# A change to a kernel

A Trainium2 kernel in Tile for eight cores. Each change is traced through the code before it is run; then its result is given, and at the end why.

## The inputs

From the reference program:

~~~python
kernel_name = 'mk_hybrid_d1_jaxref_r4_7e269e'
~~~

The reference program's inputs, by name, type and shape, before any split over the cores:

~~~text
L0_attn_a_x: bfloat16 [2, 2048, 256]
L0_attn_a_W_attn: bfloat16 [256, 768]
L0_attn_a_W_proj: bfloat16 [256, 256]
L0_attn_b_Wq: bfloat16 [256, 256]
L0_attn_b_bq: bfloat16 [256]
L0_attn_b_Wk: bfloat16 [256, 256]
L0_attn_b_bk: bfloat16 [256]
L0_attn_b_Wv: bfloat16 [256, 256]
L0_attn_b_bv: bfloat16 [256]
L0_attn_b_Wo: bfloat16 [256, 256]
L0_attn_b_bo: bfloat16 [256]
L0_attn_b_gamma: bfloat16 [256]
L0_attn_b_beta: bfloat16 [256]
L0_ffn_w1: bfloat16 [1024, 256]
L0_ffn_b1: bfloat16 [1024]
L0_ffn_w2: bfloat16 [256, 1024]
L0_ffn_b2: bfloat16 [256]
~~~

## The kernel

This version passes the check below. Parts that the changes do not touch are left out, as marked.

~~~python
import numpy as np
from concourse import bass, mybir
ALU = mybir.AluOpType
ACTF = mybir.ActivationFunctionType
AX = mybir.AxisListType
BF = mybir.dt.bfloat16
F32 = mybir.dt.float32
I32 = mybir.dt.int32
ALL = [list(range(8))]
EPS = 1e-5
SAFE = 1e30
NEG = -1e30
BACKLOG = 1.2
LAG = 1
def input_shard_spec():
    every = ("core_a", "core_b", "hbm")
    group = ("core_b", "hbm")
    return {
        "L0_attn_b_Wq": (None, group),
        "L0_attn_b_Wk": (None, group),
        "L0_attn_b_Wv": (None, group),
        "L0_attn_b_bq": (group,),
# ... lines 23 to 27 left out
def _decay_table():
    nums = np.linspace(0.0, 1.0, 512 - 16 + 1, dtype=np.float32)
    vals = 1.0 - np.power(nums, np.float32(1.0 / np.e))
    vals = np.concatenate([np.ones(15, np.float32), vals]).astype(np.float32)
    dist = np.arange(640)[None, :] - np.arange(128)[:, None]
    return np.where(dist >= 0, vals[np.clip(dist, 0, 511)], 0.0)
def _bf16(a):
    import ml_dtypes
    return np.ascontiguousarray(a.astype(ml_dtypes.bfloat16))
class Layer:
    pass
def kernel(tc, ins, outs):
    nc = tc.nc
    out = outs[0]
    x = ins["L0_attn_a_x"]
    key = np.arange(128)[:, None]
    qry = np.arange(128)[None, :]
    d_decay = nc.inline_tensor(_bf16(_decay_table()), name="c_decay")
    consts = np.concatenate(
# ... lines 47 to 55 left out
    d_consts = nc.inline_tensor(_bf16(consts), name="c_masks")
    pads = np.isin(np.arange(128) % 32, (16, 17)).astype(np.float32)[:, None]
    d_padk = nc.inline_tensor(pads, name="c_padk")
    with (
        tc.sbuf_pool(name="const", bufs=1) as cp,
        tc.sbuf_pool(name="big", bufs=1) as bp,
        tc.sbuf_pool(name="work", bufs=3) as wp,
        tc.sbuf_pool(name="probs", bufs=6) as pp,
        tc.psum_pool(name="ps_s", bufs=3) as ps_s,
        tc.psum_pool(name="ps_acc", bufs=1) as ps_acc,
        tc.psum_pool(name="ps_m", bufs=1) as ps_m,
    ):
        free_s = [True]
        mbank = ps_m.tile([128, 2, 256], F32, name="mbank")
        turn = [0]
        def mtile(shape, dt, name):
            if free_s[0]:
                return ps_s.tile(shape, dt, name=name, tag="s")
            turn[0] ^= 1
            a = mbank[0 : shape[0], turn[0], :]
            if dt is BF:
                a = a.bitcast(BF)
            a = a[:, 0 : int(np.prod(shape[1:]))]
            if len(shape) == 2:
                return a
            names = "abc"[: len(shape) - 1]
            return a.rearrange(
                f"p ({' '.join(names)}) -> p {' '.join(names)}",
                **{k: v for k, v in zip(names, shape[1:])},
            )
        pid = nc.sync.partition_id()
        x_own = cp.tile([128, 4, 256], BF, name="x_own")
# ... lines 88 to 93 left out
        for b in range(2):
            nc.sync.dma_start(
                out=x_own[64 * b : 64 * b + 64, 0, :], in_=xsrc[b][:, 0, :]
            )
        cst = cp.tile([128, 640], BF, name="cst")
        nc.scalar.dma_start(out=cst[:], in_=d_consts[:, :])
        decay2 = cp.tile([128, 512], BF, name="decay2")
# ... lines 101 to 103 left out
        padk = cp.tile([128, 1], F32, name="padk")
        nc.scalar.dma_start(out=padk[:], in_=d_padk[:, :])
        A, B = Layer(), Layer()
        A.name, B.name = "A", "B"
        grp = pid % 4
        A.wc = cp.tile([128, 2, 3, 64], BF, name="wcA")
# ... lines 110 to 114 left out
        for b in range(2):
            nc.sync.dma_start(
                out=x_own[64 * b : 64 * b + 64, 1:4, :], in_=xsrc[b][:, 1:4, :]
            )
        decay = cp.tile([128, 640], BF, name="decay")
# ... lines 120 to 122 left out
        w1s = cp.tile([128, 256], BF, name="w1s")
        nc.sync.dma_start(out=w1s[:], in_=ins["L0_ffn_w1"][:, :])
        w2s = cp.tile([128, 256], BF, name="w2s")
# ... lines 126 to 130 left out
        mhalf = cp.tile([128, 4], F32, name="mhalf")
        onesden = cp.tile([128, 32], BF, name="onesden")
        ones = cp.tile([128, 128], BF, name="ones")
        chk = cp.tile([128, 8], F32, name="chk")
        brow = cp.tile([128, 1536], BF, name="brow")
        yt = cp.tile([128, 16, 32], BF, name="yt")
        for L in (A, B):
            L.wqk = cp.tile([128, 2, 2, 4, 32], BF, name="wqk" + L.name)
            L.bias = cp.tile([128, 2], F32, name="bias" + L.name)
            L.qT = bp.tile([128, 2048], BF, name="qT" + L.name)
            L.kT = bp.tile([128, 2048], BF, name="kT" + L.name)
            L.v = bp.tile([128, 16, 4, 32], BF, name="v" + L.name)
            L.wo = cp.tile([128, 4, 256], BF, name="wo" + L.name)
        def cleared():
            nc.vector.memset(mhalf[:], -0.5)
            nc.gpsimd.memset(brow[:], 0.0)
            nc.gpsimd.memset(A.wo[:], 0.0)
            nc.gpsimd.memset(B.wo[:], 0.0)
            nc.vector.memset(A.wqk[:], 0.0)
            nc.vector.memset(onesden[:, 0:16], 0.0)
            nc.vector.memset(onesden[:, 16:32], 1.0)
            nc.vector.memset(A.bias[:, 0:1], 0.0)
            nc.vector.memset(A.v[:], 0.0)
            nc.vector.memset(ones[:], 1.0)
            nc.vector.memset(B.wqk[:], 0.0)
            nc.vector.memset(B.v[:], 1.0)
            nc.vector.memset(yt[:], 0.0)
        def padded_weights(L):
            for s in range(2):
                nc.vector.tensor_copy(
                    L.wqk[:, :, s, :, 0:16],
                    L.wc[:, :, s, :].rearrange("p a (h i) -> p a h i", h=4),
                )
        def stats_of(xs):
            n = len(xs)
            st = wp.tile([128, 4, 6], F32, name="st", bufs=4)
            mv = wp.tile([128, 4, 2], F32, name="mv", bufs=4)
            for i, v in enumerate(xs):
                nc.vector.bn_stats(st[:, i, :], v)
                nc.vector.bn_aggr(mv[:, i, :], st[:, i, :])
            r = wp.tile([128, 4], F32, name="rstd", bufs=4)
            ve = wp.tile([128, 4], F32, name="vareps", bufs=4)
            nc.vector.tensor_scalar(ve[:, 0:n], mv[:, 0:n, 1], EPS, None, op0=ALU.add)
            nc.gpsimd.tensor_tensor(r[:, 0:n], ve[:, 0:n], mhalf[:, 0:n], op=ALU.pow)
            return mv, r
        def normed(v, mv, r, i, dt=BF):
            z = wp.tile([128, 256], dt, name="z" + ("" if dt is BF else "f"))
            nc.vector.tensor_scalar(
                z[:], v, mv[:, i, 0:1], r[:, i : i + 1], op0=ALU.subtract, op1=ALU.mult
            )
            return z
        def transposed(zs):
            pt = mtile([128, len(zs), 2, 128], BF, "pt")
            for i, z in enumerate(zs):
                for a in range(2):
                    nc.tensor.transpose(pt[:, i, a, :], z[:, a * 128 : a * 128 + 128], ident)
            return pt
        def pause(t):
            if not free_s[0]:
                yield t
        def packed(zs, pt, evac=None):
            zv = zs.rearrange("p (b g) a t -> p b g a t", b=2)
            for b in range(2):
                src = pt[:, :, 64 * b : 64 * b + 64]
                if evac == "act" or b == 1 and evac == "both":
                    nc.scalar.copy(zv[:, b, 0], src)
                else:
                    nc.vector.tensor_copy(zv[:, b, 0], src)
            for b in range(2):
                (nc.gpsimd if evac == "act" else nc.vector).tensor_copy(
                    zv[:, b, 1:4].rearrange("p g a t -> p g (a t)"),
                    zv[:, b, 0:1]
                    .rearrange("p g a t -> p g (a t)")
                    .broadcast_to([128, 3, 128]),
                )
        def send_z(xs, tag):
            n = len(xs)
            mv, r = stats_of(xs)
            zs = bp.tile([128, n, 8, 2, 64], BF, name="zs" + tag, tag=f"zs{n}{tag[0]}")
            zr = bp.tile([128, n, 2, 8, 64], BF, name="zr" + tag, tag=f"zr{n}{tag[0]}")
            yield 0.45 * n + 0.9
            z = [normed(v, mv, r, i) for i, v in enumerate(xs)]
            yield 0.35 * n + 0.2
            for i in range(n):
                yield (
                    lambda: transposed([z[i]]),
                    lambda pt: packed(zs[:, i], pt[:, 0]),
                )
            with tc.collective(replica_groups=ALL, shared_outs=[zr[:]], sems=1) as cc:
                inc = 0
                for i in range(n):
                    inc += cc.remote_dma_broadcast_einops(
                        zr[:, i],
                        zs[:, i],
                        remote_sem=cc.sems[0],
                        rearrange="R p S a t -> S p a R t",
                    )
                cc.wait_inc(cc.sems[0], inc, acquire=[zr[:]])
            return zr
        def qkv(L, zr, i, j, first=False):
            w = 512 if first else 256
            def product(s, o):
                ps = mtile([128, w], F32, "psqk")
                for a in range(2):
                    nc.tensor.matmul(
                        ps[:],
                        lhsT=L.wqk[:, a, s].rearrange("p h i -> p (h i)"),
                        rhs=zr[:, i, a, o // 64 : (o + w) // 64],
                        start=a == 0,
                        stop=a == 1,
                    )
                return ps
            def biased(s, o, ps):
                d = (L.qT, L.kT)[s][:, j * 512 + o : j * 512 + o + w]
                if s == 0 and (first or L is A and j < 3):
                    nc.scalar.activation(
                        d, ps[:], ACTF.Identity, bias=L.bias[:, s : s + 1], scale=1.0
                    )
                else:
                    nc.vector.tensor_scalar(d, ps[:], L.bias[:, s : s + 1], None, op0=ALU.add)
            def values():
                pv = mtile([128, 4, 64], F32, "psv")
                for t in range(4):
                    for a in range(2):
                        nc.tensor.matmul(
                            pv[:, t, :],
                            lhsT=zr[:, i, a, 2 * t : 2 * t + 2, :].rearrange("p r t -> p (r t)"),
                            rhs=L.wc[:, a, 2, :],
                            start=a == 0,
                            stop=a == 1,
                        )
                return pv
            def kept(pv):
                o = L.v[:, 4 * j : 4 * j + 4, :, 0:16]
                src = pv[:].rearrange("p t (h i) -> p t h i", h=4)
                if L is A:
                    nc.vector.tensor_copy(o, src)
                else:
                    nc.vector.tensor_tensor(
                        o,
                        src,
                        bv_bc[:]
                        .rearrange("p (o h i) -> p o h i", o=1, h=4)
                        .broadcast_to([128, 4, 4, 16]),
                        op=ALU.add,
                    )
            for o in range(0, 512, w):
                for s in range(2):
                    yield lambda: product(s, o), lambda ps: biased(s, o, ps)
            yield values, kept
        def finish(acc, y, chk):
            T = wp.tile([128, 16, 32], F32, name="T", bufs=2)
            nc.vector.transpose(T[:].rearrange("p c i -> p (c i)"), acc)
            rec = wp.tile([128, 16], F32, name="rec")
            nc.vector.reciprocal(rec[:], T[:, :, 16])
            nc.vector.tensor_tensor(
                yt[:, :, 0:16],
                T[:, :, 0:16],
                rec[:].rearrange("p (c o) -> p c o", o=1).broadcast_to([128, 16, 16]),
                op=ALU.mult,
            )
            nc.vector.transpose(y[:], yt[:].rearrange("p c i -> p (c i)"))
            both = wp.tile([128, 16], F32, name="both")
            nc.vector.scalar_tensor_tensor(
                both[:], T[:, :, 16], 1.0, rec[:], op0=ALU.mult, op1=ALU.add, accum_out=chk
            )
        class Chunk:
            def __init__(self, L, qc, chk):
                self.L, self.qc, self.chk = L, qc, chk
                self.y = bp.tile([128, 512], BF, name=f"y{L.name}{qc}")
                d = 4 * qc
                tiles = [[k] for k in range(d)] + [[d], [d + 1, d + 3], [d + 2]]
                heavy = [t for t in tiles if t[0] >= d - 4 * (L is A)]
                light = [t for t in tiles if t not in heavy]
                order = sorted(
# ... lines 306 to 308 left out
                self.units = [Unit(self, t) for _, t in order]
                self.units[0].first = self.units[-1].last = True
                assert self.units[0].segs[0].off == 0
        class Seg:
            pass
        class Unit:
            def __init__(self, c, kts):
                self.c, self.segs, self.w = c, [], 0
                self.first = self.last = False
                q0 = 4 * c.qc
                for kt in kts:
# ... lines 320 to 324 left out
                    g.band, g.o = 0, 0
                    if c.L is A and kt >= q0 - 4:
                        g.o = 0 if g.diag else (q0 - kt) * 128
                        g.band = g.w if g.diag else min(512, 640 - g.o)
                    self.w += g.w
                    self.segs.append(g)
                self.diag = self.segs[0].diag
                self.band = sum(g.band for g in self.segs)
                self.S, self.P, self.PD = [None, None], [None, None], [None, None]
            def scores(self):
                L, c = self.c.L, self.c
                for p in range(2):
                    self.S[p] = ps_s.tile([128, 2, 512], F32, name="S", tag="s")
                for g in self.segs:
                    for h in range(4):
                        nc.tensor.matmul(
                            self.S[h // 2][:, h % 2, g.pos : g.pos + g.w],
                            lhsT=L.kT[32 * h : 32 * h + 32, g.kt * 128 : g.kt * 128 + 128],
                            rhs=L.qT[32 * h : 32 * h + 32, c.qc * 512 + g.off : c.qc * 512 + 512],
                            start=True,
                            stop=not (g.diag and L is A),
                        )
                    if g.diag and L is A:
                        for h in range(4):
                            nc.tensor.matmul(
                                self.S[h // 2][:, h % 2, g.pos : g.pos + 128],
                                lhsT=ident,
                                rhs=neg_kq,
                                start=False,
                                stop=True,
                            )
            def exp(self, p):
                w, n = self.w, self.band
                now[0] += 0.07 + w * 2 * 0.82e-3
                P = self.P[p] = pp.tile([128, 2, 512], BF, name="P")
                nc.scalar.activation(P[:, :, 0:w], self.S[p][:, :, 0:w], ACTF.Exp, scale=0.25)
                if self.diag and self.c.L is B:
                    busy(0.07 + 0.14 * len(self.segs))
                    for g in self.segs:
                        m = P[:, :, g.pos : g.pos + 128]
                        nc.vector.tensor_tensor(m, m, tri2, op=ALU.mult)
                if n:
                    busy(0.05 + n * 2 * 0.55e-3)
                    PD = self.PD[p] = pp.tile([128, 2, 512], BF, name="PD")
                    t = decay2 if len(self.segs) == 2 else decay[:, self.segs[0].o :]
                    nc.vector.tensor_tensor(
                        PD[:, :, 0:n],
                        P[:, :, 0:n],
                        t[:, 0:n].rearrange("p (o q) -> p o q", o=1).broadcast_to([128, 2, n]),
                        op=ALU.mult,
                    )
            def weigh(self):
                L, c = self.c.L, self.c
                if self.first:
                    c.acc = ps_acc.tile([128, 512], F32, name="acc", tag="acc")
                for g in self.segs:
                    last = self.last and g is self.segs[-1]
                    for h in range(4):
                        nc.tensor.matmul(
                            c.acc[32 * h : 32 * h + 32, g.off : 512],
                            lhsT=onesden[:] if L is A else L.v[:, g.kt, h, :],
                            rhs=self.P[h // 2][:, h % 2, g.pos : g.pos + g.w],
                            start=self.first,
                            stop=last and not g.band,
                            skip_group_check=True,
                        )
                    if g.band:
                        for h in range(4):
                            nc.tensor.matmul(
                                c.acc[32 * h : 32 * h + 32, g.off : g.off + g.band],
                                lhsT=L.v[:, g.kt, h, :],
                                rhs=self.PD[h // 2][:, h % 2, g.pos : g.pos + g.band],
                                start=False,
                                stop=last,
                                skip_group_check=True,
                            )
                if self.last:
                    busy(2.1)
                    finish(c.acc[:], c.y, c.chk)
        def shift_by_max(L, qc):
            for t in range(4):
                q0 = qc * 512 + t * 128
                M = wp.tile([128, 4, 32], BF, name="M", bufs=1)
                nc.vector.memset(M[:], 0.0)
                for h in range(4):
                    nb = q0 // 512 + 1
                    mx = wp.tile([128, 4], F32, name="mx", bufs=1)
                    for kb in range(nb):
                        w = min(512, q0 + 128 - kb * 512)
                        S = mtile([128, 512], F32, "Sm")
# ... lines 415 to 421 left out
                        T = wp.tile([128, 512], F32, name="Tm", bufs=1)
# ... lines 423 to 433 left out
                    m = wp.tile([128, 1], F32, name="m1", bufs=1)
# ... lines 435 to 452 left out
        def redo(c):
            L = c.L
            shift_by_max(L, c.qc)
            acc = wp.tile([128, 512], F32, name="acc_redo", bufs=1)
            nc.vector.memset(acc[:], 0.0)
            for u in [g for u in c.units for g in u.segs]:
                w, kt = u.w, u.kt
                P = wp.tile([128, 4, 512], BF, name="P_redo", bufs=1)
                for h in range(4):
                    S = mtile([128, 512], F32, "S_redo")
# ... lines 463 to 484 left out
                if u.band:
                    n = u.band
                    PD = wp.tile([128, 4, 512], BF, name="PD_redo", bufs=1)
# ... lines 488 to 507 left out
            c2 = wp.tile([128, 1], F32, name="c2", bufs=1)
            finish(acc[:], c.y, c2[:])
        def send_y(chunks, tag):
            n = len(chunks)
            yr = bp.tile([128, 8, n, 64], BF, name="yr" + tag, tag=f"yr{n}")
            with tc.collective(replica_groups=ALL, shared_outs=[yr[:]], sems=1) as cc:
                inc = 0
                for i, c in enumerate(chunks):
# ... lines 516 to 520 left out
                    )
                cc.wait_inc(cc.sems[0], inc, acquire=[yr[:]])
            return yr
        def project(L, yr, i):
# ... lines 525 to 546 left out
        def hidden(z_t, R0, n, bias):
            ph = mtile([128, n, 128], F32, "ph")
            for q in range(n):
                R = R0 + q
# ... lines 551 to 567 left out
        def front(L, chunks, hp, tag, last=False):
# ... lines 569 to 572 left out
            for i, c in enumerate(chunks):
                c.xa = bp.tile([128, 256], F32, name=f"xa_{c.qc}", tag=f"xa_{c.qc}")
# ... lines 575 to 584 left out
                else:
                    t = wp.tile([128, 256], F32, name="yo")
# ... lines 587 to 592 left out
                u = wp.tile([128, 256], F32, name="yn")
# ... lines 594 to 603 left out
            zt = wp.tile([128, 2, 2, 128], BF, name="zt", bufs=2)
# ... lines 605 to 616 left out
            for i in range(n):
                for R in range(0, 8, 2):
                    yield (
                        lambda: hidden(zt[:, i], R, 2, False),
                        lambda ph: nc.vector.tensor_tensor(
# ... lines 622 to 625 left out
                            .broadcast_to([128, 2, 128]),
                            op=ALU.add,
                        ),
                    )
        def gelu(hp, n, tag):
            yield from pause(0.5)
            hT = bp.tile([128, n, 8, 128], BF, name="hT" + tag, tag=f"hT{n}")
            nc.scalar.activation(
                hT[:].rearrange("p n r t -> p (n r t)"),
                hp.rearrange("p n r t -> p (n r t)"),
                ACTF.Gelu,
            )
            now[0] += 2.56 + 0.85 * n
            return hT
        def back(chunks, outs_, hT):
            def product(i):
                po = mtile([128, 256], F32, "po")
                nc.tensor.matmul(
                    po[:], lhsT=ones[:], rhs=brow[:, 1024:1280], start=True, stop=False
                )
                for R in range(8):
                    nc.tensor.matmul(
                        po[:],
                        lhsT=hT[:, i, R, :],
                        rhs=wT[:, :, 256 + 32 * R : 256 + 32 * R + 32],
                        start=False,
                        stop=R == 7,
                    )
                return po
            for i, c in enumerate(chunks):
                yield (
                    lambda: product(i),
                    lambda po: nc.vector.tensor_tensor(outs_[i], c.xa[:], po[:], op=ALU.add),
                )
        def hidden_rows(n, tag):
            return bp.tile([128, n, 8, 128], BF, name="hp" + tag, tag=f"hp{n}")
        def end_a(chunks, hp, tag, last=False):
            for c in chunks:
                c.x2 = bp.tile([128, 256], F32, name=f"x2_{c.qc}", tag=f"x2_{c.qc}")
                c.x2b = bp.tile([128, 256], F32, name=f"x2b_{c.qc}", tag=f"x2b_{c.qc}")
            hT = hp if last else (yield from gelu(hp, len(chunks), "A" + tag))
            yield from back(chunks, [c.x2[:] for c in chunks], hT)
            zr = yield from send_z([c.x2[:] for c in chunks], "B" + tag)
            for c in chunks:
                nc.gpsimd.tensor_tensor(c.x2b[:], c.x2[:], bet[:], op=ALU.add)
            yield from pause(1.7 + 0.75 * len(chunks))
            while not have_b:
                yield 0.5
            for i, c in enumerate(chunks):
                yield from qkv(B, zr, i, c.qc)
                ready.add(c.qc)
        def end_b(chunks, hp, tag, flags=False, last=False):
            n = len(chunks)
            w = 258 if flags else 256
            x4 = bp.tile([128, n, w], BF, name="x4" + tag, tag=f"x4{n}")
            og = bp.tile([128, 8, n, w], BF, name="og" + tag, tag=f"og{n}")
            if flags:
                ok = wp.tile([128, 8], BF, name="ok", bufs=1)
                nc.vector.tensor_scalar(ok[:], chk[:], SAFE, None, op0=ALU.is_lt)
                with nc.allow_low_precision("counts up to eight"):
                    nc.vector.tensor_reduce(
                        x4[:, 0, 256:257], ok[:], axis=AX.X, op=ALU.add
                    )
                nc.vector.memset(x4[:, 0, 257:258], 0.0)
            hT = hp if last else (yield from gelu(hp, n, "B" + tag))
            yield from back(chunks, [x4[:, i, 0:256] for i in range(n)], hT)
            yield from pause(0.5)
            with tc.collective(replica_groups=ALL, shared_outs=[og[:]], sems=1) as cc:
                inc = 0
                for i in range(n):
                    inc += cc.remote_dma_broadcast_einops(
                        og[:, :, i], x4[:, i, :], remote_sem=cc.sems[0], repeat="R p f -> S p R f"
                    )
                cc.wait_inc(cc.sems[0], inc, acquire=[og[:]])
            for i, c in enumerate(chunks):
                j = c.qc
                for b in range(2):
                    eng = nc.scalar if free_s[0] and b == 1 else nc.sync
                    eng.dma_start(
                        out=out[b, j * 512 : j * 512 + 512, :].rearrange(
# ... lines 706 to 708 left out
                    )
            return og
        def signs(w, tag):
            lt = wp.tile([128, 256], BF, name="lt" + tag, bufs=1)
            nc.vector.tensor_scalar(lt[:], w[:], 0.0, None, op0=ALU.is_lt)
            sg = wp.tile([128, 256], BF, name="sg" + tag, bufs=1)
            nc.vector.scalar_tensor_tensor(
                sg[:], w[:], 0.0, lt[:], op0=ALU.is_gt, op1=ALU.subtract
            )
            return sg
        def abs_sum(w, tag):
            al = wp.tile([128, 1], F32, name="al" + tag, bufs=1)
            nc.vector.tensor_reduce(
                al[:], w[:], axis=AX.X, op=ALU.add, apply_absolute_value=True
            )
            return al
        def run(gen):
            while True:
                try:
                    got = next(gen)
                    if isinstance(got, tuple):
                        got[1](got[0]())
                except StopIteration as e:
                    return e.value
        ENG = {
            mybir.EngineType.PE,
            mybir.EngineType.Activation,
            mybir.EngineType.DVE,
        }
        zrA = [
            bp.tile([128, 1, 2, 8, 64], BF, name=f"zrA{j}", tag=f"zrA{j}") for j in range(4)
        ]
        def early(j, mv, r, i, evac):
            z = normed(x_own[:, j, :], mv, r, i)
            pt = transposed([z])
            zs = bp.tile([128, 1, 8, 2, 64], BF, name=f"zsA{j}", tag=f"zsA{j}")
            packed(zs[:, 0], pt[:, 0], evac)
            return zs
        def exchanged(js, zss):
            with tc.collective(
                replica_groups=ALL, shared_outs=[zrA[j][:] for j in js], sems=1
            ) as cc:
                inc = 0
                for j, zs in zip(js, zss):
                    inc += cc.remote_dma_broadcast_einops(
                        zrA[j][:, 0],
                        zs[:, 0],
                        remote_sem=cc.sems[0],
                        rearrange="R p S a t -> S p a R t",
                    )
                cc.wait_inc(cc.sems[0], inc, acquire=[zrA[j][:] for j in js])
        with tc.manual_schedule(engines=ENG):
            cleared()
            mv0, r0 = stats_of([x_own[:, 0, :]])
            nc.vector.tensor_copy(A.bias[:, 1:2], padk[:])
            padded_weights(A)
            zs0 = early(0, mv0, r0, 0, "both")
            exchanged([0], [zs0])
            mv1, r1 = stats_of([x_own[:, 1, :]])
            zs1 = early(1, mv1, r1, 0, "both")
            exchanged([1], [zs1])
            mv2, r2 = stats_of([x_own[:, j, :] for j in (2, 3)])
            first = qkv(A, zrA[0], 0, 0, first=True)
            for _ in range(2):
                fill, empty = next(first)
                empty(fill())
        for n, o, c in (
            ("L0_ffn_b1", 0, 1024),
            ("L0_ffn_b2", 1024, 256),
            ("L0_attn_b_bo", 1280, 256),
        ):
            nc.sync.dma_start(
                out=brow[0:1, o : o + c], in_=ins[n].rearrange("(o c) -> o c", o=1)
            )
        for L, n in ((A, "L0_attn_a_W_proj"), (B, "L0_attn_b_Wo")):
            w = ins[n].rearrange("(g h i) d -> h i g d", g=4, h=4)
            for h in range(4):
                nc.sync.dma_start(out=L.wo[32 * h : 32 * h + 16, :, :], in_=w[h])
        B.wc = cp.tile([128, 2, 3, 64], BF, name="wcB")
        for s, n in enumerate(("q", "k", "v")):
            nc.sync.dma_start(
                out=B.wc[:, :, s, :],
                in_=ins["L0_attn_b_W" + n].rearrange("(a p) c -> p a c", p=128),
            )
        b_small = cp.tile([128, 2], BF, name="b_small")
        for s, n in enumerate(("q", "k")):
            bv = ins["L0_attn_b_b" + n].rearrange("(h i o) -> h i o", h=4, o=1)
# ... lines 796 to 799 left out
        bv_bc = cp.tile([128, 64], BF, name="bv_bc")
        gam = cp.tile([128, 256], BF, name="gam")
        bet = cp.tile([128, 256], BF, name="bet")
# ... lines 803 to 807 left out
        wT = cp.tile([128, 8, 512], BF, name="wT")
        b1T = cp.tile([128, 8], F32, name="b1T")
        def ffn_weights():
            wsend = cp.tile([128, 512], BF, name="wsend")
            al2 = abs_sum(w2s, "2")
            parts = wp.tile([128, 4], BF, name="parts", bufs=1)
            rest = wp.tile([128, 2], F32, name="rest", bufs=1)
# ... lines 815 to 822 left out
            alpha2 = wp.tile([128, 1], F32, name="alpha2", bufs=1)
            def folded():
                ps = mtile([128, 4], F32, "ps_al")
                for k in range(3):
                    nc.tensor.matmul(
                        ps[:, 0:1],
                        lhsT=fold,
                        rhs=parts[:, k : k + 1],
                        start=k == 0,
                        stop=k == 2,
                    )
                return ps
            yield folded, lambda ps: nc.vector.tensor_copy(alpha2[:], ps[:, 0:1])
            al1 = abs_sum(w1s, "1")
            nc.vector.tensor_scalar(al1[:], al1[:], 1.0 / 256, None, op0=ALU.mult)
            s1 = signs(w1s, "1")
            nc.vector.tensor_scalar(s1[:], s1[:], al1[:, 0:1], None, op0=ALU.mult)
            yield 1.0
            yield (
                lambda: transposed([s1]),
                lambda p1: nc.vector.tensor_copy(
                    wsend[:, 0:256].rearrange("p (a c) -> p a c", a=2), p1[:, 0]
                ),
            )
            s2 = signs(w2s, "2")
            nc.vector.tensor_scalar(s2[:], s2[:], alpha2[:, 0:1], None, op0=ALU.mult)
            yield 1.0
            yield (
                lambda: transposed([s2]),
                lambda p2: nc.vector.tensor_copy(
                    wsend[:, 256:512].rearrange("p (q a d) -> p a q d", q=4, a=2),
                    p2[:, 0].rearrange("p a (q d) -> p a q d", q=4),
                ),
            )
            def biases():
                ps = mtile([128, 8], F32, "psb1")
                for R in range(8):
                    nc.tensor.matmul(
                        ps[:, R : R + 1],
                        lhsT=brow[:, R * 128 : R * 128 + 128],
                        rhs=ones[:, 0:1],
                        start=True,
                        stop=True,
                    )
                return ps
            yield biases, lambda ps: nc.vector.tensor_copy(b1T[:], ps[:])
            with tc.collective(replica_groups=ALL, shared_outs=[wT[:]], sems=1) as cc:
                inc = cc.remote_dma_broadcast_einops(
                    wT[:], wsend[:], remote_sem=cc.sems[0], repeat="R p f -> S p R f"
                )
                cc.wait_inc(cc.sems[0], inc, acquire=[wT[:]])
            yield from pause(3.0)
            have_w.append(True)
        def prepare_b():
            padded_weights(B)
            yield 0.75
            bz = cp.tile([128, 2], F32, name="bz")
            nc.vector.memset(bz[:], 0.0)
            for h in range(4):
                nc.vector.tensor_copy(
                    bz[32 * h : 32 * h + 16, :], b_small[32 * h : 32 * h + 16, :]
                )
            nc.vector.tensor_copy(B.bias[:, 0:1], bz[:, 0:1])
            nc.vector.tensor_add(B.bias[:, 1:2], bz[:, 1:2], padk[:])
            have_b.append(True)
        ready_a, ready, have_w, have_b = {0}, set(), [], []
        now = [0.0]
        vector = [0.0]
        def busy(t):
            vector[0] = max(vector[0], now[0]) + t
        def start_a():
            for j in (1, 2):
                yield from qkv(A, zrA[j], 0, j)
                ready_a.add(j)
            yield from ffn_weights()
            yield from qkv(A, zrA[3], 0, 3)
            ready_a.add(3)
            yield from prepare_b()
        ca = [Chunk(A, j, chk[:, j : j + 1]) for j in range(4)]
        cb = [Chunk(B, j, chk[:, 4 + j : 5 + j]) for j in range(4)]
        for i, c in enumerate(cb):
            c.of_a = ca[i]
        hps = {}
        def after(c):
            L, i = c.L, c.qc
            if L is A:
                if i == 0:
                    return
                cs = ca[0:2] if i == 1 else [c]
                tag = "PPQY"[i]
                hp = hidden_rows(len(cs), "A" + tag)
                yield from front(A, cs, hp[:], tag)
                yield from end_a(cs, hp[:], tag)
            elif i == 1:
                hps[B] = hidden_rows(3, "BX")
                yield from front(B, cb[0:2], hps[B][:, 0:2], "P")
                have_p.add(B)
            elif i == 2:
                yield from front(B, cb[2:3], hps[B][:, 2:3], "Q")
                while B not in have_p:
                    yield 0.5
                yield from end_b(cb[0:3], hps[B][:], "X")
            elif i == 3:
                hp = hidden_rows(1, "BY")
                yield from front(B, cb[3:4], hp[:], "Y", last=True)
                og_last.append((yield from end_b(cb[3:4], hp[:], "Y", flags=True, last=True)))
        have_p = set()
        og_last = []
        stream = [u for c in ca + cb for u in c.units]
        side, due = [[], [start_a()]], [0.0, 0.0]
        held, full = [None, None], []
        def start(k, gen):
            if not side[k]:
                due[k] = now[0]
            side[k].append(gen)
        def step(lanes=(0, 1)):
            if vector[0] > now[0] + BACKLOG:
                return
            if full:
                k, empty, ps = full.pop()
                empty(ps)
                busy(0.45)
            for k in lanes:
                while side[k] and due[k] <= now[0] and not (full and full[0][0] == k):
                    if held[k] is None:
                        try:
                            got = next(side[k][0])
                        except StopIteration:
                            side[k].pop(0)
                            continue
                        if not isinstance(got, tuple):
                            due[k] = now[0] + got
                            continue
                        held[k] = got
                    if full:
                        break
                    fill, empty = held[k]
                    held[k] = None
                    full.append((k, empty, fill()))
        def force(lanes):
            now[0] = max(now[0], vector[0] - BACKLOG)
            if not full:
                now[0] = max(now[0], min(due[k] for k in lanes if side[k]))
            step(lanes)
        def need(u):
            have = ready_a if u.c.L is A else ready
            while u.c.qc not in have:
                force([1] if u.c.L is A or u.c.qc == 2 else [0])
        with tc.manual_schedule(engines=ENG):
            n = len(stream)
            stream[0].scores()
            run(first)
            exchanged([2, 3], [early(j, mv2, r2, j - 2, "act") for j in (2, 3)])
            free_s[0] = False
            done = 0
            def weigh(k):
                u = stream[k]
                u.weigh()
                if u.last and k < n - 1:
                    start(1 if u.c in (ca[2], cb[1]) else 0, after(u.c))
            for k, u in enumerate(stream):
                u.exp(0)
                if k + 1 < n:
                    need(stream[k + 1])
                    stream[k + 1].scores()
                step()
                u.exp(1)
                while done <= k - LAG - stream[done].first:
                    weigh(done)
                    done += 1
                step()
            while done < n:
                weigh(done)
                done += 1
            while full or any(side):
                force((0, 1))
            free_s[0] = True
            run(after(cb[3]))
        ps = mtile([1, 8], F32, "pschk")
        nc.tensor.matmul(
            ps[:], lhsT=ones[:, 0:1], rhs=og_last[0][:, :, 0, 256], start=True, stop=True
        )
        cnt = wp.tile([1, 1], I32, name="cnt", bufs=1)
        nc.vector.tensor_reduce(cnt[:], ps[:], axis=AX.X, op=ALU.min)
        v = nc.values_load(
            cnt[0:1, 0:1],
            engines=(
                mybir.EngineType.PE,
                mybir.EngineType.Activation,
                mybir.EngineType.DVE,
                mybir.EngineType.Pool,
                mybir.EngineType.SP,
            ),
            min_val=0,
            max_val=1024,
        )
        with tc.If(v < 1024):
            for L, cs in ((A, ca), (B, cb)):
                for c in cs:
                    redo(c)
                    hp = hidden_rows(1, L.name + "R")
                    run(front(L, [c], hp[:], "R", last=True))
                    if L is A:
                        run(end_a([c], hp[:], "R", last=True))
                    else:
                        run(end_b([c], hp[:], "R", last=True))
~~~

## The check

Each version is built for the chip and then run in the instruction-level simulator with its race detector on. The run must end, and the outputs must be finite and agree with the reference within bounds. A version can fail by a data race, a semaphore race, a deadlock, NaN or inf, wrong values, a read of memory that it has not written, or a refusal by the build. The simulator fills memory that was never written with NaN and refuses most reads of bytes that still belong to an earlier tile. Tile gives a tile its slot at its first write; tiles of one tag take their slots in the order in which the code first writes them, while other ready work may be reordered; a deadlock over slots is found when the kernel is built.

## Change 1, to the kernel above

~~~diff
--- before.py
+++ after.py
@@ -153,7 +153,6 @@
             nc.vector.memset(A.v[:], 0.0)
             nc.vector.memset(ones[:], 1.0)
             nc.vector.memset(B.wqk[:], 0.0)
-            nc.vector.memset(B.v[:], 1.0)
             nc.vector.memset(yt[:], 0.0)
         def padded_weights(L):
             for s in range(2):
@@ -229,11 +228,12 @@
             return zr
         def qkv(L, zr, i, j, first=False):
             w = 512 if first else 256
-            def product(s, o):
-                ps = mtile([128, w], F32, "psqk")
+            def product(s, o, ps=None):
+                if ps is None:
+                    ps = mtile([128, w], F32, "psqk")
                 for a in range(2):
                     nc.tensor.matmul(
-                        ps[:],
+                        ps,
                         lhsT=L.wqk[:, a, s].rearrange("p h i -> p (h i)"),
                         rhs=zr[:, i, a, o // 64 : (o + w) // 64],
                         start=a == 0,
@@ -275,8 +275,8 @@
                         op=ALU.add,
                     )
             for o in range(0, 512, w):
-                for s in range(2):
-                    yield lambda: product(s, o), lambda ps: biased(s, o, ps)
+                for s in (1, 0) if first else (0, 1):
+                    yield lambda ps=None: product(s, o, ps), lambda ps: biased(s, o, ps)
             yield values, kept
         def finish(acc, y, chk):
             T = wp.tile([128, 16, 32], F32, name="T", bufs=2)
@@ -744,34 +744,31 @@
             zs = bp.tile([128, 1, 8, 2, 64], BF, name=f"zsA{j}", tag=f"zsA{j}")
             packed(zs[:, 0], pt[:, 0], evac)
             return zs
-        def exchanged(js, zss):
+        def sent(cc, sem, j, zs):
+            return cc.remote_dma_broadcast_einops(
+                zrA[j][:, 0], zs[:, 0], remote_sem=sem, rearrange="R p S a t -> S p a R t"
+            )
+        with tc.manual_schedule(engines=ENG | {mybir.EngineType.Pool}):
+            cleared()
             with tc.collective(
-                replica_groups=ALL, shared_outs=[zrA[j][:] for j in js], sems=1
+                replica_groups=ALL, shared_outs=[zrA[0][:], zrA[1][:]], sems=2
             ) as cc:
-                inc = 0
-                for j, zs in zip(js, zss):
-                    inc += cc.remote_dma_broadcast_einops(
-                        zrA[j][:, 0],
-                        zs[:, 0],
-                        remote_sem=cc.sems[0],
-                        rearrange="R p S a t -> S p a R t",
-                    )
-                cc.wait_inc(cc.sems[0], inc, acquire=[zrA[j][:] for j in js])
-        with tc.manual_schedule(engines=ENG):
-            cleared()
-            mv0, r0 = stats_of([x_own[:, 0, :]])
-            nc.vector.tensor_copy(A.bias[:, 1:2], padk[:])
-            padded_weights(A)
-            zs0 = early(0, mv0, r0, 0, "both")
-            exchanged([0], [zs0])
-            mv1, r1 = stats_of([x_own[:, 1, :]])
-            zs1 = early(1, mv1, r1, 0, "both")
-            exchanged([1], [zs1])
-            mv2, r2 = stats_of([x_own[:, j, :] for j in (2, 3)])
-            first = qkv(A, zrA[0], 0, 0, first=True)
-            for _ in range(2):
-                fill, empty = next(first)
-                empty(fill())
+                mv0, r0 = stats_of([x_own[:, 0, :]])
+                nc.vector.tensor_copy(A.bias[:, 1:2], padk[:])
+                padded_weights(A)
+                zs0 = early(0, mv0, r0, 0, "both")
+                inc0 = sent(cc, cc.sems[0], 0, zs0)
+                mv1, r1 = stats_of([x_own[:, 1, :]])
+                cc.wait_inc(cc.sems[0], inc0, acquire=[zrA[0][:]])
+                zs1 = early(1, mv1, r1, 0, "both")
+                inc1 = sent(cc, cc.sems[1], 1, zs1)
+                first = qkv(A, zrA[0], 0, 0, first=True)
+                for _ in range(2):
+                    fill, empty = next(first)
+                    empty(fill())
+                mv2, r2 = stats_of([x_own[:, j, :] for j in (2, 3)])
+                nc.gpsimd.memset(B.v[:], 1.0)
+                cc.wait_inc(cc.sems[1], inc1, acquire=[zrA[1][:]])
         for n, o, c in (
             ("L0_ffn_b1", 0, 1024),
             ("L0_ffn_b2", 1024, 256),
@@ -885,15 +882,17 @@
             nc.vector.tensor_copy(B.bias[:, 0:1], bz[:, 0:1])
             nc.vector.tensor_add(B.bias[:, 1:2], bz[:, 1:2], padk[:])
             have_b.append(True)
-        ready_a, ready, have_w, have_b = {0}, set(), [], []
+        ready_a, ready, have_w, have_b = {0, 1}, set(), [], []
         now = [0.0]
         vector = [0.0]
         def busy(t):
             vector[0] = max(vector[0], now[0]) + t
         def start_a():
-            for j in (1, 2):
-                yield from qkv(A, zrA[j], 0, j)
-                ready_a.add(j)
+            while hooks:
+                yield 0.1
+            yield from second
+            yield from qkv(A, zrA[2], 0, 2)
+            ready_a.add(2)
             yield from ffn_weights()
             yield from qkv(A, zrA[3], 0, 3)
             ready_a.add(3)
@@ -971,9 +970,32 @@
         with tc.manual_schedule(engines=ENG):
             n = len(stream)
             stream[0].scores()
+            free_s[0] = False
             run(first)
-            exchanged([2, 3], [early(j, mv2, r2, j - 2, "act") for j in (2, 3)])
-            free_s[0] = False
+            z23 = [normed(x_own[:, j, :], mv2, r2, j - 2) for j in (2, 3)]
+            second = qkv(A, zrA[1], 0, 1, first=True)
+            both = ps_s.tile([128, 2, 512], F32, name="psqk1", tag="s")
+            def chunk_one():
+                fill, empty = next(second)
+                empty(fill(both[:, turn2.pop(), :]))
+            turn2 = [1, 0]
+            def chunks_two_three():
+                zss = []
+                for j in (2, 3):
+                    pt = transposed([z23[j - 2]])
+                    zss.append(
+                        bp.tile([128, 1, 8, 2, 64], BF, name=f"zsA{j}", tag=f"zsA{j}")
+                    )
+                    packed(zss[-1][:, 0], pt[:, 0], "act")
+                with tc.collective(
+                    replica_groups=ALL,
+                    shared_outs=[zrA[2][:], zrA[3][:]],
+                    sems=1,
+                    stream="chunks 2 and 3",
+                ) as cc:
+                    inc = sum(sent(cc, cc.sems[0], j, zss[j - 2]) for j in (2, 3))
+                    cc.wait_inc(cc.sems[0], inc, acquire=[zrA[2][:], zrA[3][:]])
+            hooks = {(0, 0): chunk_one, (0, 1): chunk_one, (1, 1): chunks_two_three}
             done = 0
             def weigh(k):
                 u = stream[k]
@@ -982,11 +1004,13 @@
                     start(1 if u.c in (ca[2], cb[1]) else 0, after(u.c))
             for k, u in enumerate(stream):
                 u.exp(0)
+                hooks.pop((k, 0), lambda: None)()
                 if k + 1 < n:
                     need(stream[k + 1])
                     stream[k + 1].scores()
                 step()
                 u.exp(1)
+                hooks.pop((k, 1), lambda: None)()
                 while done <= k - LAG - stream[done].first:
                     weigh(done)
                     done += 1
~~~

### Trace

1. The diff, hunk by hunk.
 - `cleared` loses the DVE memset of `B.v`.
 - `product` takes an optional `ps` and passes `ps` instead of `ps[:]` to matmul.
 - `qkv` yields K before Q when `first`, and its lambda takes `ps=None`.
 - `exchanged` becomes `sent`. Chunks 0 and 1 share one collective with two semaphores. Pool joins the first manual schedule, and `B.v` is set there by `nc.gpsimd.memset`.
 - `ready_a` starts as `{0, 1}`; `start_a` waits for `hooks`, then drains `second`.
 - `free_s[0] = False` moves before `run(first)`. New names include `z23`, `second`, `both` (tag "s", two banks), `turn2` and `hooks`. A collective with a `stream` name carries chunks 2 and 3.
 - The main loop pops hooks after each `exp`.

2. `B.v` bytes. The ones are now written by `nc.gpsimd.memset(B.v[:], 1.0)`, SBUF only, which is legal for Pool. Later accesses are `kept` for B (columns 0:16), `weigh` and `redo`, all later in the code. Tile orders them through the access history. Closed.

3. Could Pool's fixed order hang the first exchange? Pool's order is: memsets of `brow`, `A.wo`, `B.wo`; pow 0; pow 1; pow 2; memset `B.v`. The sends and waits, if Pool carries them, fall as send 0, pow 1, wait 0, send 1, pow 2, memset, wait 1. Each core sends chunk 0 before waiting for chunk 0, and send 0 needs pow 0, DVE, PE and ACT work that precedes it. Pow 1 needs `x_own[:, 1, :]`, a DMA on the sync queue. Send 1 may stand behind wait 0, but every peer's send 0 precedes its own wait 0. Nothing before a send needs a later wait, so there is no cycle.

4. Do the two semaphores mix? Chunk 0 increments `cc.sems[0]` and is awaited with `inc0`; chunk 1 increments `cc.sems[1]` and is awaited with `inc1`. A fast peer's chunk 1 cannot fill chunk 0's count. The Trainium skill's advice of one semaphore per in-flight transfer is met. `zrA[0]` is acquired before `first` reads it, and `zrA[1]` before `second` does.

5. `product` operand. With `free_s` false, `mtile` returns a slice, and `both[:, i, :]` is a slice too. In the first schedule and in `redo`'s path, `ps` is the tile itself, without `[:]`. `biased` still uses `ps[:]`. Whether the builder takes a bare tile as a matmul output is not shown by any line; it remains a residual doubt, not a finding.

6. PSUM slots. Tag "s" is 3 × 4 KiB = 6 banks, plus `acc` and `mbank`, one each: 8. Early use is `pt` 0, `pt` 1, then psqk K and psqk Q: four tiles through three slots, each evacuated in the same code order. After that, S0(0) and S1(0) come from `stream[0].scores()` and `both` takes the third slot at its first write, in hook (0, 0).

7. Does `stream[1].scores()` deadlock now that `both` holds a slot? S0(1) takes the slot that exp(0) of unit 0 frees. S1(1) needs S1(0)'s slot, freed by `u.exp(1)`, which the code writes later, on ACT. ACT's next work there is exactly that exponential: its input is S1(0), already written, and its output is P, of which six buffers exist. Hook (0, 0) puts K's bias on DVE (`s == 1`), not ACT, and the `step()` in between only gets `yield 0.1`. So ACT proceeds, the slot opens and PE continues. The second product, into `both[:, 1, :]`, follows in PE order; Q's bias follows exp(1) on ACT. Then `both` is released, without any wait upon later scores. No cycle.

8. `both` halves. `turn2 = [1, 0]` pops 0, then 1; each half is [128, 512] F32, exactly one 2 KiB bank. K goes to the first and Q to the second. PE filling one bank while DVE reads the other is not a bank conflict. `lambda ps=None` binds `s` and `o` late, but `fill` is called before the generator advances: s=1, o=0, then s=0, o=0.

9. `ready_a = {0, 1}`: are chunk 1's Q, K and V written before use in code order? Chunk 0 has three units, so stream[3] is chunk 1's first and its scores are issued at k=2. Q and K came at k=0. For V: at k=0 `start_a` yields 0.1 while `hooks` is nonempty. With a 512-wide unit 0, `now` is 0.91, then 1.82; the second `step` sets due to 1.92. At k=1, with either 512 or 256 columns, `now` reaches at least 2.31, then 2.80, and the first `step` sets due to at least 2.41. Hook (1, 1) empties `hooks`, so the second `step` enters `second`, issues `values` and puts it in `full`. At k=2's first `step`, `kept` writes `A.v[:, 4:8]`.

10. Could BACKLOG suppress that? Each exp adds at most 0.613 to `vector`. At k=1, with `now` 3.64, `vector` is near 4.25, below 4.84. For narrow units the increment on `vector` (about 0.33) is below that on `now` (0.49). At k=2 the same holds. The weigh loop at k=2 admits only unit 0 (0 <= 2 - 1 - 1), so V of chunk 1 precedes chunk 1's weighing. Closed by `full.pop()` with `empty(ps)`.

11. `mbank` halves. `run(first)` now uses `mbank` for `values`: [128, 4, 64] is 256 columns, one half, emptied directly by `kept`. In hook (1, 1) two transposes take both halves; a pending `pv` in `full` would be overwritten. At that point lane 0 is empty and lane 1 has only yielded delays, so `full` is empty. Each `pt` is [128, 1, 2, 128] bf16, 256 of the half's 512 elements, unit step and even runs, legal for the transpose. Tile serializes same-bank accesses within `mbank`, so the ACT copies and PE writes do not collide; PE waits there for copies that follow exp(1).

12. `z23` stays live from before the loop until hook (1, 1): two "z" tiles of three, with no other `normed` call between. Its writers are DVE before the loop, its reader PE. `mv2` and `r2` are within four buffers. `zsA2` and `zsA3` keep their tags, one allocation each. Pool copies only SBUF in `packed(..., "act")`; PSUM is read by ACT.

13. Chunks 2 and 3. Both sends add to one semaphore, and the wait is for the full sum before acquiring both, so no partial count is used. `start_a` reads `zrA[2]` only after the hook traced the acquire, because `hooks` is empty only then. `stream="chunks 2 and 3"` names a separate stream; how the builder treats it is not shown. Every core traces the same collectives in the same order.

14. Weighing. The riskiest new access is `both` holding the third PSUM slot across `stream[1].scores()`; it closes because `u.exp(1)` on ACT depends only on S1(0). The early `ready_a` claim closes through `yield from second` at k=1 and `kept` at k=2. No fault follows from the printed lines; the bare `ps` operand and the `stream` argument leave some doubt. The forecast is a pass.

Verdict before the run: it passes the check (chance of passing: 80 in 100).

### Result

The version passed the check.

## Why change 1 passed

A near version read memory that it had not written, or went out of bounds:

~~~text
concourse.bass_interp.WorkerFailure: Worker process crashed during simulation: 1 (exit code 1), 2 (exit code 1), 3 (exit code 1), 4 (exit code 1), 5 (exit code 1), 6 (exit code 1), 7 (exit code 1), 8 (exit code 1)
Worker 1 raised RuntimeError: Attempt to read data for sbuf tensor zrA2_162 (id: 34) accessed memory that's uninitialized
(The other workers' errors are in this exception's `raised`, and on stderr.)
~~~

From that version to this one:

~~~diff
--- before.py
+++ after.py
@@ -889,5 +889,5 @@
             vector[0] = max(vector[0], now[0]) + t
         def start_a():
-            while turn2:
+            while hooks:
                 yield 0.1
             yield from second
@@ -1005,5 +1005,5 @@
             for k, u in enumerate(stream):
                 u.exp(0)
-                hooks.get((k, 0), lambda: None)()
+                hooks.pop((k, 0), lambda: None)()
                 if k + 1 < n:
                     need(stream[k + 1])
@@ -1011,5 +1011,5 @@
                 step()
                 u.exp(1)
-                hooks.get((k, 1), lambda: None)()
+                hooks.pop((k, 1), lambda: None)()
                 while done <= k - LAG - stream[done].first:
                     weigh(done)
~~~

The riskiest point is when `start_a` may trace `qkv(A, zrA[2], 0, 2)`. `zrA[2]` is filled only by the collective in `chunks_two_three`, run at hook (1, 1). Of this core's reads and writes of those buffers, its `cc.wait_inc(..., acquire=[zrA[2][:], zrA[3][:]])` binds only those traced after it, and by default it executes nothing itself.

Here `while hooks: yield 0.1` together with `hooks.pop` keeps `start_a` idle until (1, 1) has been taken. No `step()` runs between that pop and the hook's return, so the sends and the acquire precede every read of `zrA[2]`.

The near version waited on `turn2`, which two `chunk_one` calls empty at (0, 1), still in trip k=0. That trip's second `step()` then issued `values` of `second`. The first `step()` of k=1 ran `kept`, exhausted `second` and issued `product` on `zrA[2]`, before hook (1, 1). Nothing had been traced that fills the buffer, which matches the message: `zrA2_162` "accessed memory that's uninitialized". `get` left the dictionary full, which was harmless under `while turn2`; under `while hooks`, only `pop` lets the loop end. The deciding rule, that a read must be traced after the acquire, comes from the settled tool facts.

On a chip. No chip run of this version is shown, and a pass in the simulator leaves that open.

The trace in hindsight. The forecast was right. Step 13 decided it: "`hooks` is empty only then" is the guard the near version lacked. Step 9 traced the same guard with numbers that recount correctly.

Step 10 is false where it says the weigh loop at k=2 "admits only unit 0". Unit 1 has `first` false, and 1 <= 2 - 1 - 0 admits it as well. Both belong to chunk 0, so chunk 1's V still comes first.

Step 3 guessed that waits might stand on Pool; by default `wait_inc` holds no engine. The result settles for the build and simulator the doubts over the bare `ps` operand and the `stream` argument. Step 14 ranked the PSUM slot of `both` above the hook order; the near run shows the latter as a real failure.

To carry over. When a change moves a collective into a hook called during a traced loop, check that the generator reading its output waits on a condition that it can find true only after that hook has traced its acquire, not on one emptied by an earlier hook.
